# A change to a kernel

A Trainium2 kernel in Tile for eight cores. Each change is traced through the code before it is run; then its result is given, and at the end why.

## The inputs

From the reference program:

~~~python
kernel_name = 'mk_vit_tower_postln_d1_tok_img256_r4_409163'
~~~

The reference program's inputs, by name, type and shape, before any split over the cores:

~~~text
x: bfloat16 [8, 64, 128, 64]
L0_tok_W: bfloat16 [64, 1152]
L0_ffn_router_w: bfloat16 [8, 64]
L0_ffn_w1: bfloat16 [8, 64, 64]
L0_ffn_b1: bfloat16 [8, 64]
L0_ffn_w2: bfloat16 [8, 64, 64]
L0_ffn_b2: bfloat16 [8, 64]
~~~

## The kernel

This version passes the check below.

~~~python
import math
from contextlib import ExitStack
import numpy as np
import concourse.bass as bass
from concourse import mybir
from concourse.libnrt import PhysicalAddress
from concourse.replica_groups import get_dma_mask_from_physical, logical_to_physical_core_id
F32 = mybir.dt.float32
BF = mybir.dt.bfloat16
AF = mybir.ActivationFunctionType
OP = mybir.AluOpType
AX = mybir.AxisListType
ALL = [list(range(8))]
C = 64
NT = 8
E = 8
OW = 65
VW = 66
NORM_FLOOR = 1e-24
LN_EPS = 1e-5
LN_SHIFT = 24
SYM = (1, 2, 3)
def input_shard_spec():
    return {"x": (("core_a", "core_b", "hbm"), None, None, None)}
def bc(ap, n):
    k = len(ap.shape)
    return ap.unsqueeze(k).to_broadcast([*ap.shape, n])
def dft_rows():
    import ml_dtypes
    p, f = np.arange(16), np.arange(9)
    ang = 2 * np.pi * np.outer(f, p) / 16
    d = np.concatenate([np.cos(ang), -np.sin(ang)]) / 4.0
    hi = d.astype(ml_dtypes.bfloat16)
    lo = (d - hi.astype(np.float64)).astype(ml_dtypes.bfloat16)
    rows = np.zeros((4, 32, 2, 16), ml_dtypes.bfloat16)
    rows[:, :18, 0], rows[:, :18, 1] = hi, lo
    return rows.reshape(128, 32)
def route(arm, rank, sender=None):
    chip = arm.logical - arm.logical % 8
    src = arm.pa.phys if sender is None else logical_to_physical_core_id(chip + sender)
    dst = logical_to_physical_core_id(chip + rank)
    pa = PhysicalAddress.from_phys(dst)
    return {"pid": pa.pnc, "routing_id": pa.rid}, get_dma_mask_from_physical(src, dst)
def kernel(tc, ins, outs):
    nc = tc.nc
    x, W = ins["x"], ins["L0_tok_W"]
    rw, w1, b1, w2, b2 = (ins["L0_ffn_" + k] for k in ("router_w", "w1", "b1", "w2", "b2"))
    out = outs[0]
    dft = nc.inline_tensor(dft_rows(), name="dft_rows")
    with (
        tc.tile_pool(name="const", bufs=1) as cp,
        tc.tile_pool(name="work", bufs=1) as wp,
        tc.tile_pool(name="e", bufs=6) as ep,
        tc.tile_pool(name="pss", bufs=2, space=bass.MemoryType.PSUM) as pss,
        tc.tile_pool(name="pso", bufs=1, space=bass.MemoryType.PSUM) as pso,
    ):
        nc.scalar.preload_act_table_set("natural_log_exp_and_others")
        wr = cp.tile([128, 16, C], BF, name="wr")
        wv = W[:, :].rearrange("(g d) (r c) -> g r d c", g=4, c=C)
        dsb = cp.tile([128, 2, 16], BF, name="dsb")
        nc.gpsimd.dma_start(out=dsb[:].rearrange("p a b -> p (a b)"), in_=dft[:, :])
        for g in range(4):
            (nc.sync if g % 2 == 0 else nc.scalar).dma_start(out=wr[32 * g : 32 * g + 18], in_=wv[g])
        xt = wp.tile([128, 72, C], BF, name="xt")
        for a, b in ((0, 24), (24, 48), (48, 72)):
            bb = min(b, 64)
            nc.sync.dma_start(out=xt[0:64, a:b, :], in_=x[0, :, a:b, :])
            nc.scalar.dma_start(out=xt[64:128, a:bb, :], in_=x[0, :, 64 + a : 64 + bb, :])
        w1d = cp.tile([128, E, C], BF, name="w1d")
        w1v = w1[:, :, :].rearrange("e d h -> d e h")
        w2p = cp.tile([128, 4, C], BF, name="w2p")
        b2s = cp.tile([8, C], BF, name="b2s")
        b1r = cp.tile([4, 128], BF, name="b1r")
        rwr = cp.tile([8, 2, C], BF, name="rwr")
        warm = cp.tile([128, 512], BF, name="warm")
        nc.vector.memset(warm[:], 0.0)
        eps = cp.tile([128, 1], F32, name="eps")
        nc.vector.memset(eps[:], LN_EPS * 2.0**LN_SHIFT)
        shift = cp.tile([128, 1], F32, name="shift")
        nc.vector.memset(shift[:], 0.5 * LN_SHIFT * math.log(2.0))
        FW = NT * 128
        own = wp.tile([128, FW + NT * VW], BF, name="own")
        def features(block):
            return block[:, 0:FW].rearrange("p (t n) -> p t n", n=128)
        def values(block):
            return block[:, FW:].rearrange("p (t w) -> p t w", w=VW)
        ftd, vm = features(own), values(own)
        nc.vector.memset(vm[:, :, C : C + 1], 5.0)
        idt = cp.tile([128, 128], BF, name="idt")
        nc.gpsimd.memset(idt[:], 0.0)
        nc.gpsimd.affine_select(
            out=idt[:], in_=idt[:], compare_op=OP.not_equal, fill=1.0, base=0, pattern=[[-1, 128]], channel_multiplier=1
        )
        oacc = wp.tile([128, NT, OW], F32, name="oacc")
        nc.gpsimd.memset(oacc[:], 0.0)
        full = [wp.tile([128, 8, 4 * C], BF, name=f"full{b}") for b in range(2)]
        for b in range(2):
            nc.gpsimd.memset(full[b][:], 0.0)
        nc.gpsimd.dma_start(out=w1d[0:64], in_=w1v)
        nc.gpsimd.dma_start(out=w1d[64:128], in_=w1v)
        nc.gpsimd.dma_start(out=w2p[:], in_=w2[:, :, :].rearrange("(k e) h d -> (e h) k d", e=2))
        nc.gpsimd.dma_start(out=b2s[:], in_=b2[:, :])
        nc.gpsimd.dma_start(out=b1r[:], in_=b1[:, :].rearrange("(k e) h -> k (e h)", e=2))
        nc.gpsimd.dma_start(out=rwr[:, 0, :], in_=rw[:, :])
        nc.gpsimd.dma_start(out=rwr[:, 1, :], in_=rw[:, :])
        res2 = cp.tile([128, C], BF, name="res2")
        nc.gpsimd.tensor_add(out=res2[:], in0=idt[:, 0:64], in1=idt[:, 64:128])
        nc.gpsimd.tensor_scalar(out=res2[:], in0=res2[:], scalar1=2.0, scalar2=1.0, op0=OP.mult, op1=OP.mult)
        sel = cp.tile([8, E, C], BF, name="sel")
        nc.gpsimd.tensor_copy(sel[:], bc(idt[0:8, 0:8], C))
        def rsqrt(dst, src, bias=0.0):
            nc.scalar.activation(dst, src, AF.Ln, scale=float(2**LN_SHIFT), bias=bias)
            nc.scalar.activation(dst, dst, AF.Exp, scale=-0.5, bias=shift[:])
        h = wp.tile([128, NT, C], F32, name="h")
        f = wp.tile([128, NT, C], F32, name="f")
        ss = wp.tile([128, NT], F32, name="ss")
        rn = wp.tile([128, NT], F32, name="rn")
        mx = wp.tile([128, NT], F32, name="mx")
        negm = wp.tile([128, NT], F32, name="negm")
        em = wp.tile([128, NT], F32, name="em")
        sq = wp.tile([128, NT, C], F32, name="sq")
        vp = wp.tile([128, NT, OW], BF, name="vp")
        def ks(ap, hf):
            return ap.rearrange("p (a k) d -> p a k d", a=2)[:, :, 2 * hf : 2 * hf + 2]
        def ks2(ap, hf):
            return ap.rearrange("p (a k) -> p a k", a=2)[:, :, 2 * hf : 2 * hf + 2]
        def keep_warm(n, tag="ro"):
            wps = pso.tile([128, 512], F32, name="wps", tag=tag)
            for _ in range(n):
                nc.tensor.matmul(wps[:], lhsT=warm[:, 0:128], rhs=warm[:], start=True, stop=True)
        weff = cp.tile([128, 16, C], BF, name="weff")
        xq = wp.tile([128, 8, 9, C], BF, name="xq")
        def fold():
            psw = [pss.tile([128, 2, 512], F32, name="psw", tag="s") for _ in range(2)]
            for d in range(16):
                for part in range(2):
                    for g in range(4):
                        rows = slice(32 * g, 32 * g + 18)
                        nc.tensor.matmul(
                            psw[g // 2][0:64, g % 2, d * 16 : d * 16 + 16],
                            lhsT=wr[rows, d, :],
                            rhs=dsb[rows, part, :],
                            start=(part == 0),
                            stop=(part == 1),
                        )
            def keep(g2, hf, copy):
                src = psw[g2][0:64, :, 0:256].rearrange("c g (d p) -> c p g d", p=16)
                copy(weff[64 * hf : 64 * hf + 64, :, 32 * g2 : 32 * g2 + 32].rearrange("c p (g d) -> c p g d", g=2), src)
            keep(0, 0, nc.vector.tensor_copy)
            keep(1, 0, nc.scalar.copy)
            keep(1, 1, nc.scalar.copy)
            keep(0, 1, nc.scalar.copy)
        def regroup(m0, m1):
            if m1 == 9:
                nc.vector.tensor_copy(xt[64:128, 64:72, :], xt[64:128, 63:64, :].to_broadcast([64, 8, C]))
            nc.vector.tensor_copy(
                xq[:, :, m0:m1, :], xt[:, 8 * m0 : 8 * m1, :].rearrange("c (m q) v -> c q m v", q=8)
            )
        def embed(hf):
            psh = pss.tile([128, 2, 8, C], F32, name="psh", tag="s")
            for kk in range(2):
                for p in range(16):
                    for th in range(2):
                        rows = slice(th * 64, th * 64 + 64)
                        m0 = 2 * (2 * hf + kk) + p // 8
                        nc.tensor.matmul(
                            psh[:, th, kk, :],
                            lhsT=xq[rows, p % 8, m0 : m0 + 2, :].rearrange("c m v -> c (m v)"),
                            rhs=weff[rows, p, :],
                            start=(p == 0),
                            stop=(p == 15),
                        )
            return psh[:, :, 0:2, :]
        def square(hf, hp):
            nc.scalar.activation(ks(sq[:], hf), hp, AF.Square)
        def sums(hf):
            nc.vector.reduce_sum(out=ks2(ss[:], hf), in_=ks(sq[:], hf), axis=AX.X)
            nc.vector.tensor_scalar_max(ks2(ss[:], hf), ks2(ss[:], hf), NORM_FLOOR)
            rsqrt(ks2(rn[:], hf), ks2(ss[:], hf))
        def normalize(hf, hp):
            nc.vector.tensor_mul(ks(vm[:, :, 0:C], hf), hp, bc(ks2(rn[:], hf), C))
        def flip(hf):
            pst = pso.tile([128, 2, 2, 128], BF, name="pst", tag=("t", "y0")[hf])
            for th in range(2):
                for k in range(2):
                    for u in range(2):
                        nc.tensor.transpose(
                            pst[64 * u : 64 * u + 64, th, k, :], vm[:, 4 * th + 2 * hf + k, 0:C], idt[:]
                        )
            return pst
        def flipped(hf, pst):
            nc.vector.tensor_copy(
                ftd[:].rearrange("p (a k) d -> p a k d", a=2)[:, :, 2 * hf : 2 * hf + 2], pst[:]
            )
        got = [[wp.tile([128, 4 * OW], BF, name=f"got{b}{d}") for d in SYM] for b in range(2)]
        blocks = [wp.tile([128, FW + NT * VW], BF, name=f"block{d}") for d in range(1, 5)]
        fr, vr = [features(b) for b in blocks], [values(b) for b in blocks]
        shared = [ap[:] for ap in (*blocks, *got[0], *got[1], *full)]
        scope = ExitStack()
        cc = scope.enter_context(tc.collective(replica_groups=ALL, shared_outs=shared, sems=17))
        free = list(cc.sems)
        def exchange(*messages):
            sems = [free.pop(0) for _ in messages]
            for arm in tc.SwitchCoreId([mybir.EngineType.Pool], n=128):
                me = arm.logical % 8
                for sem, (away, dst, src) in zip(sems, messages):
                    target, mask = route(arm, (me + away) % 8)
                    cc.remote_dma(dst, src, remote_sem=sem, dma_engine_mask=mask, **target)
                for sem, (away, dst, _) in zip(sems, messages):
                    _, mask = route(arm, me, (me - away) % 8)
                    cc.wait_inc(sem, bin(mask).count("1"), acquire=[dst])
        def gather():
            messages = [(7, part_[0], part_[1]) for part_ in ((blocks[0][:, p], own[:, p]) for p in (slice(0, FW), slice(FW, FW + NT * VW)))]
            messages += [(8 - d, blocks[d - 1][:], own[:]) for d in (4, 2, 3)]
            exchange(*messages)
        negm4 = wp.tile([128, NT], F32, name="negm4")
        em4 = wp.tile([128, NT], F32, name="em4")
        vp4 = wp.tile([128, NT, OW], BF, name="vp4")
        ysave = [wp.tile([128, 4, OW], F32, name=f"ysave{d}") for d in SYM]
        part = [[wp.tile([128, 4 * OW], BF, name=f"part{b}{d}") for d in SYM] for b in range(2)]
        units, state, groups = [], {}, {}
        class Sums:
            def __init__(self, tag, c, members, close=None, more=0):
                self.tag, self.c, self.close = tag, c, close
                self.count, self.total, self.y = 0, 8 * len(members) + more, None
                for n in members:
                    groups[n] = self
            def add(self, o, lhsT, rhs):
                if self.y is None:
                    self.bank = pso.tile([128, 512], F32, name=self.tag, tag=self.tag)
                    self.y = self.bank[:, 0 : 4 * OW].rearrange("p (o w) -> p o w", w=OW)
                out = self.y[:].rearrange("p o w -> p (o w)") if o is None else self.y[:, o, :]
                nc.tensor.matmul(
                    out,
                    lhsT=lhsT,
                    rhs=rhs,
                    start=(self.count == 0),
                    stop=(self.count >= self.total - 4),
                    skip_group_check=True,
                )
                self.count += 1
                if self.count == self.total and self.close is not None:
                    self.close(self.y)
        def unit(d, t, c):
            units.append((d, ((t, c), (t + 1, c))))
            return len(units) - 1
        def qk(n):
            if n is None:
                return
            d, blocks = units[n]
            sc = pss.tile([128, 1024], F32, name="sc", tag="s")
            row, col = (fr[3] if d == 4 else ftd), (fr[d - 1] if d in SYM else ftd)
            for u, (t, c) in enumerate(blocks):
                rows = slice(64 * u, 64 * u + 64)
                nc.tensor.matmul(
                    sc[:, 512 * u : 512 * u + 512],
                    lhsT=row[rows, t, :],
                    rhs=col[rows, 4 * c : 4 * c + 4, :].rearrange("p q t -> p (q t)"),
                    start=True,
                    stop=True,
                )
            e = ep.tile([128, NT, 128], BF, name="e")
            ef = e[:].rearrange("p c t -> p (c t)")
            bias = negm4 if d == 4 else negm
            for u, (t, c) in enumerate(blocks):
                cols = slice(512 * u, 512 * u + 512)
                nc.scalar.activation(ef[:, cols], sc[:, cols], AF.Exp, bias=bias[:, t : t + 1])
            state[n] = [e, None]
        def columns(n):
            d, blocks = units[n]
            e = state[n][0]
            for u, (t, c) in enumerate(blocks):
                for o in range(4):
                    groups[n].add(o, e[:, 4 * u + o, :], (vp4 if d == 4 else vp)[:, t, :])
        def turn(n):
            e = state[n][0]
            tp = pso.tile([128, NT, 128], BF, name="tp", tag="t")
            for c in range(NT):
                nc.tensor.transpose(tp[:, c, :], e[:, c, :], idt[:])
            et = ep.tile([128, NT, 128], BF, name="et")
            nc.vector.tensor_copy(et[:], tp[:])
            state[n][1] = et
        late = []
        def rows_():
            if not late:
                return
            d, blocks = units[late[0]]
            et = state[late.pop()][1]
            ro = pso.tile([128, 2, OW], F32, name="ro", tag="ro")
            for u, (t, c) in enumerate(blocks):
                for o in range(4):
                    nc.tensor.matmul(
                        ro[:, u, :],
                        lhsT=et[:, 4 * u + o, :],
                        rhs=vr[d - 1][:, 4 * c + o, 0:OW],
                        start=(u == 0 and o == 0),
                        stop=(o == 3),
                        skip_group_check=True,
                    )
            for u, (t, c) in enumerate(blocks):
                nc.vector.scalar_tensor_tensor(
                    out=oacc[:, t, :], in0=ro[:, u, :], scalar=em[:, t : t + 1], in1=oacc[:, t, :], op0=OP.mult, op1=OP.add
                )
        def work(n):
            if units[n][0] in SYM:
                turn(n)
                rows_()
                columns(n)
                late.append(n)
            else:
                columns(n)
                rows_()
        def run(pairs, after, hooks):
            for i, (a, b) in enumerate(pairs):
                nxt = pairs[i + 1] if i + 1 < len(pairs) else after
                def hook(place):
                    for step in hooks.get((i, place), ()):
                        step()
                together = units[a][0] in SYM and units[b][0] in SYM
                qk(nxt[0])
                hook(0)
                if together:
                    qk(nxt[1])
                    turn(a)
                    rows_()
                    columns(a)
                    columns(b)
                    late.append(a)
                    hook(1)
                    turn(b)
                    rows_()
                    late.append(b)
                else:
                    work(a)
                    hook(1)
                    qk(nxt[1])
                    hook(2)
                    work(b)
                hook(3)
        b1t = cp.tile([128, 4], F32, name="b1t")
        rwt = cp.tile([128, 8], BF, name="rwt")
        u = wp.tile([128, NT, C], F32, name="u")
        hl = wp.tile([128, NT, 2, C], BF, name="hl")
        stat6 = wp.tile([128, NT, 6], F32, name="stat6")
        mv = wp.tile([128, NT, 2], F32, name="mv")
        rstd = wp.tile([128, NT], F32, name="rstd")
        ht = [wp.tile([128, 512], BF, name=f"ht{b}") for b in range(2)]
        g = [wp.tile([128, 4, 512], BF, name=f"g{b}") for b in range(2)]
        g2 = [wp.tile([128, 4, 512], BF, name=f"g2{b}") for b in range(2)]
        top = wp.tile([128, NT, 8], F32, name="top")
        pr = wp.tile([128, NT, E], F32, name="pr")
        keep = wp.tile([128, NT, E], F32, name="keep")
        tot = wp.tile([128, NT], F32, name="tot")
        two = wp.tile([128, NT], F32, name="two")
        comb = wp.tile([128, NT, E], BF, name="comb")
        ct = [wp.tile([8, 512], BF, name=f"ct{b}") for b in range(2)]
        cen = wp.tile([128, NT, C], F32, name="cen")
        zo = wp.tile([128, 2, 4 * C], BF, name="zo")
        half = [slice(0, 4), slice(4, 8)]
        def small_weights():
            pt = pso.tile([128, 1024], BF, name="pt", tag="ro")
            nc.tensor.transpose(pt[:, 0:4], b1r[:], idt[0:4, 0:4])
            nc.tensor.transpose(pt[:, 4:12], rwr[:].rearrange("e r d -> e (r d)"), idt[0:8, 0:8])
            nc.vector.tensor_copy(b1t[:], pt[:, 0:4])
            nc.vector.tensor_copy(rwt[:], pt[:, 4:12])
        def send(b):
            exchange(*[(d, got[b][d - 1][:], part[b][d - 1][:]) for d in SYM])
        def combine(b, add):
            for d in SYM:
                add(None, idt[:], got[b][d - 1][:])
        def collect(b, y):
            nc.vector.tensor_add(out=oacc[:, half[b], :], in0=oacc[:, half[b], :], in1=y[:])
        def blend(b, y, first=0, last=4):
            for t in range(first, last + 1):
                if t < last:
                    k = 4 * b + t
                    nc.vector.scalar_tensor_tensor(
                        out=u[:, k], in0=f[:, k], scalar=y[:, t, C : C + 1], in1=y[:, t, 0:C], op0=OP.mult, op1=OP.add
                    )
                if t > first:
                    k = 4 * b + t - 1
                    nc.vector.scalar_tensor_tensor(
                        out=sq[:, k],
                        in0=u[:, k],
                        scalar=1.0,
                        in1=u[:, k],
                        op0=OP.mult,
                        op1=OP.mult,
                        accum_out=ss[:, k : k + 1],
                    )
                if t == 3:
                    least(b, y)
        def least(b, y):
            s = half[b]
            nc.vector.tensor_scalar(out=two[:, s], in0=y[:, :, C], scalar1=1.0, scalar2=1.0, op0=OP.mult, op1=OP.mult)
            nc.vector.scalar_tensor_tensor(
                out=two[:, s], in0=two[:, s], scalar=NORM_FLOOR, in1=two[:, s], op0=OP.mult, op1=OP.mult
            )
        def floor(b):
            s = half[b]
            nc.vector.tensor_max(ss[:, s], ss[:, s], two[:, s])
        def spreads(src, b, first=0, last=4):
            for t in range(first, last):
                nc.vector.bn_stats(out=stat6[:, 4 * b + t, :], in_=src[:, t, :])
        def moments(b):
            for t in range(4 * b, 4 * b + 4):
                nc.vector.bn_aggr(out=mv[:, t, :], in_=stat6[:, t, :])
        def stats(src, b):
            spreads(src, b)
            moments(b)
        def residual(b):
            for t in range(4 * b, 4 * b + 4):
                nc.vector.scalar_tensor_tensor(
                    out=u[:, t], in0=u[:, t], scalar=rn[:, t : t + 1], in1=h[:, t], op0=OP.mult, op1=OP.add
                )
        def center(src, b, eng=nc.vector):
            s = half[b]
            eng.tensor_sub(out=cen[:, s], in0=src, in1=mv[:, s, 0:1].to_broadcast([128, 4, C]))
        def scale_rows(b):
            s = half[b]
            nc.vector.tensor_mul(hl[:, s, 0, :], cen[:, s], bc(rstd[:, s], C))
            for t in range(4 * b, 4 * b + 4):
                nc.vector.scalar_tensor_tensor(
                    out=hl[:, t, 1, :],
                    in0=cen[:, t],
                    scalar=rstd[:, t : t + 1],
                    in1=hl[:, t, 0, :],
                    op0=OP.mult,
                    op1=OP.subtract,
                )
        def tokens(b):
            psx = pso.tile([128, 4, 128], BF, name="psx", tag="t")
            for t in range(4):
                nc.tensor.transpose(psx[:, t, :], hl[:, 4 * b + t].rearrange("p r d -> p (r d)"), idt[:])
            nc.vector.tensor_copy(
                ht[b][:].rearrange("p (t a v) -> p t a v", a=2, v=C),
                psx[:].rearrange("p t w -> p (t w)").rearrange("p (a t v) -> p t a v", a=2, v=C),
            )
        def route_in(b):
            s = half[b]
            if b == 0:
                psl = spare.bank[:, 4 * OW : 4 * OW + 4 * E].rearrange("p (t e) -> p t e", e=E)
            else:
                psl = pso.tile([128, 4, E], F32, name="psl", tag="ro")[:]
            for t in range(4):
                nc.tensor.matmul(
                    psl[:, t, :],
                    lhsT=ht[b][:, t * 128 : t * 128 + 128],
                    rhs=rwt[:],
                    start=(b == 1),
                    stop=True,
                    skip_group_check=True,
                )
            for t in range(4):
                nc.vector.max(out=top[:, 4 * b + t, :], in_=psl[:, t, :])
            nc.vector.tensor_sub(out=pr[:, s], in0=psl, in1=top[:, s, 0:1].to_broadcast([128, 4, E]))
            nc.vector.tensor_tensor(
                out=keep[:, s], in0=psl, in1=top[:, s, 1:2].to_broadcast([128, 4, E]), op=OP.is_ge
            )
        def route_exp(b):
            nc.scalar.activation(pr[:, half[b]], pr[:, half[b]], AF.Exp)
        def route_out(b):
            s = half[b]
            nc.vector.tensor_mul(keep[:, s], keep[:, s], pr[:, s])
            nc.vector.reduce_sum(out=tot[:, s], in_=pr[:, s], axis=AX.X)
            nc.vector.reduce_sum(out=two[:, s], in_=keep[:, s], axis=AX.X)
        def route_end(b):
            s = half[b]
            nc.vector.scalar_tensor_tensor(
                out=two[:, s], in0=tot[:, s], scalar=1e-12, in1=two[:, s], op0=OP.mult, op1=OP.max
            )
            nc.vector.reciprocal(two[:, s], two[:, s])
            nc.vector.tensor_mul(comb[:, s], keep[:, s], bc(two[:, s], E))
        def route_turn(b):
            psc = pso.tile([8, 4, 128], BF, name="psc", tag="t")
            for t in range(4):
                nc.tensor.transpose(psc[:, t, :], comb[:, 4 * b + t, :], idt[:])
            return psc
        def route_keep(b, psc):
            nc.vector.tensor_copy(ct[b][:], psc[:].rearrange("p t w -> p (t w)"))
        def hidden_in(b, kk):
            psg = pss.tile([128, 2, 512], F32, name="psg", tag="s")
            for i in range(2):
                k = 2 * kk + i
                nc.tensor.matmul(
                    psg[:, i, :],
                    lhsT=w1d[:, 2 * k : 2 * k + 2, :].rearrange("d e h -> d (e h)"),
                    rhs=ht[b][:],
                    start=True,
                    stop=True,
                )
            return psg
        def hidden_out(b, kk, psg, steps):
            for i in steps:
                k = 2 * kk + i
                nc.scalar.activation(g[b][:, k, :], psg[:, i, :], AF.Gelu, bias=b1t[:, k : k + 1])
        pb = [wp.tile([128, 4, 512], BF, name=f"pb{b}") for b in range(2)]
        def spread(b, kk, tags=None):
            if tags is None:
                psb = pss.tile([128, 2, 512], F32, name="psb", tag="s")
                dst = [psb[:, i, :] for i in range(2)]
            else:
                dst = [pso.tile([128, 512], F32, name="psb1", tag=tag)[:] for tag in tags]
            for i in range(2):
                k = 2 * kk + i
                nc.tensor.matmul(
                    dst[i],
                    lhsT=sel[:, 2 * k : 2 * k + 2, :].rearrange("d e h -> d (e h)"),
                    rhs=ct[b][:],
                    start=True,
                    stop=True,
                )
            return dst
        def keep_weights(b, kk, psb, i):
            nc.scalar.copy(pb[b][:, 2 * kk + i, :], psb[i])
        def weigh(b, k, eng, psb=None):
            src = pb[b][:, k, :] if psb is None else psb[k % 2]
            eng.tensor_mul(g2[b][:, k, :], g[b][:, k, :], src)
        def second(b, psy, steps):
            for n in steps:
                left, right = (
                    (g2[b][:, n], w2p[:, n, :]) if n < 4 else ((ht[b], res2[:]) if n == 4 else (ct[b], b2s[:]))
                )
                for t in range(4):
                    nc.tensor.matmul(
                        psy[:, t, :],
                        lhsT=left[:, t * 128 : t * 128 + 128],
                        rhs=right,
                        start=(n == 4 and t == 0),
                        stop=(n == steps[-1]),
                        skip_group_check=True,
                    )
        def final(b, eng):
            eng.tensor_mul(zo[:, b].rearrange("p (t d) -> p t d", d=C), cen[:, half[b]], bc(rstd[:, half[b]], C))
        expo = cp.tile([128, 4], F32, name="expo")
        nc.gpsimd.memset(expo[:], -0.5)
        def power(b):
            s = half[b]
            nc.gpsimd.tensor_scalar(
                out=rstd[:, s], in0=mv[:, s, 1], scalar1=LN_EPS, scalar2=1.0, op0=OP.add, op1=OP.mult
            )
            nc.gpsimd.tensor_tensor(out=rstd[:, s], in0=rstd[:, s], in1=expo[:], op=OP.pow)
        with tc.manual_schedule(
            engines={
                mybir.EngineType.PE,
                mybir.EngineType.Activation,
                mybir.EngineType.DVE,
                mybir.EngineType.Pool,
            }
        ):
            keep_warm(8)
            fold()
            regroup(0, 3)
            regroup(3, 6)
            keep_warm(4)
            hp0 = embed(0)
            regroup(6, 9)
            hp1 = embed(1)
            keep_warm(5)
            square(0, hp0)
            square(1, hp1)
            sums(0)
            sums(1)
            normalize(0, hp0)
            pst0 = flip(0)
            normalize(1, hp1)
            keep_warm(1)
            pst1 = flip(1)
            flipped(0, pst0)
            nc.vector.tensor_mul(mx[:], ss[:], rn[:])
            flipped(1, pst1)
            nc.vector.scalar_tensor_tensor(
                out=negm[:], in0=mx[:], scalar=-1.0, in1=rn[:], op0=OP.mult, op1=OP.mult
            )
            nc.vector.tensor_copy(vm[:, :, C + 1 : C + 2], negm[:].unsqueeze(2))
            nc.scalar.copy(ks(h[:], 0), hp0)
            nc.scalar.copy(ks(h[:], 1), hp1)
            keep_warm(3)
            nc.scalar.activation(em[:], negm[:], AF.Exp, scale=-1.0)
            nc.vector.tensor_mul(vp[:], vm[:, :, 0:OW], bc(em[:], OW))
            gather()
            t2 = (0, 2, 4, 6)
            light0 = [unit(0, t, 0) for t in t2] + [unit(4, t, 0) for t in t2]
            light1 = [unit(0, t, 1) for t in t2] + [unit(4, t, 1) for t in t2]
            Sums("y1", 0, light0, close=lambda y: collect(0, y))
            last = Sums("y1", 1, light1, more=5)
            def keep_second(d):
                return lambda y: nc.vector.tensor_copy(ysave[d - 1][:], y[:])
            def first_part(d):
                return lambda y: nc.vector.tensor_copy(part[0][d - 1][:], y[:].rearrange("p o w -> p (o w)"))
            def second_part(d):
                if d == 3:
                    return lambda y: nc.vector.tensor_copy(part[1][d - 1][:], y[:].rearrange("p o w -> p (o w)"))
                return lambda y: nc.vector.tensor_add(
                    out=part[1][d - 1][:],
                    in0=y[:].rearrange("p o w -> p (o w)"),
                    in1=ysave[d - 1][:].rearrange("p o w -> p (o w)"),
                )
            up = {d: [unit(d, t, 1) for t in (0, 2)] for d in SYM}
            left = {d: [unit(d, t, 0) for t in t2] for d in SYM}
            down = {d: [unit(d, t, 1) for t in (4, 6)] for d in SYM}
            for d in SYM:
                Sums("y0", 0, left[d], close=first_part(d))
            for d in (1, 2):
                Sums("y0", 1, up[d], close=keep_second(d))
                spare = Sums("y0", 1, down[d], close=second_part(d))
            Sums("y0", 1, up[3] + down[3], close=second_part(3))
            sym0 = up[1] + left[1] + up[2] + left[2] + left[3] + up[3]
            sym1 = down[3] + down[1] + down[2]
            pairs = [(light0[0], light0[1])]
            pairs += list(zip(light0[2:], sym0[:6]))
            pairs += list(zip(sym0[6::2], sym0[7::2]))
            p2 = len(pairs)
            pairs += list(zip(light1[:6], sym1))
            pairs += [(light1[6], light1[7])]
            def opposite():
                small_weights()
                nc.vector.tensor_copy(negm4[:], vr[3][:, :, C + 1])
                nc.scalar.activation(em4[:], negm4[:], AF.Exp, scale=-1.0)
                nc.vector.tensor_mul(vp4[:], vr[3][:, :, 0:OW], bc(em4[:], OW))
            def scaled():
                nc.vector.tensor_mul(f[:], h[:], bc(rn[:], C))
                nc.vector.tensor_scalar(out=f[:], in0=f[:], scalar1=0.8, scalar2=1.0, op0=OP.mult, op1=OP.mult)
            def combine_first():
                y = pso.tile([128, 4, OW], F32, name="yc", tag="y1")
                for d in SYM:
                    nc.tensor.matmul(
                        y[:].rearrange("p o w -> p (o w)"),
                        lhsT=idt[:],
                        rhs=got[0][d - 1][:],
                        start=(d == SYM[0]),
                        stop=(d == SYM[-1]),
                    )
                collect(0, y)
            s0 = half[0]
            psg = [None, None]
            def start_hidden(kk):
                psg[kk] = hidden_in(0, kk)
            hooks = {
                (0, 0): [scaled],
                (0, 1): [lambda: keep_warm(1)],
                (0, 3): [lambda: keep_warm(1)],
                (1, 1): [lambda: keep_warm(1)],
                (1, 3): [opposite],
                (p2 - 2, 3): [lambda: send(0)],
                (p2 - 1, 1): [combine_first],
                (p2 - 1, 3): [lambda: blend(0, oacc[:, half[0]], 0, 2)],
                (p2, 3): [
                    lambda: blend(0, oacc[:, half[0]], 2, 4),
                    lambda: floor(0),
                    lambda: nc.gpsimd.tensor_tensor(out=rn[:, s0], in0=ss[:, s0], in1=expo[:], op=OP.pow),
                ],
                (p2 + 1, 3): [lambda: residual(0)],
                (p2 + 2, 3): [
                    lambda: stats(u[:, s0], 0),
                    lambda: power(0),
                    lambda: center(u[:, s0], 0),
                ],
                (p2 + 3, 3): [lambda: scale_rows(0)],
                (p2 + 5, 0): [lambda: tokens(0)],
                (p2 + 5, 1): [lambda: route_in(0)],
                (p2 + 5, 2): [lambda: route_exp(0)],
                (p2 + 5, 3): [lambda: send(1)],
                (p2 + 6, 0): [lambda: start_hidden(0), lambda: route_out(0)],
                (p2 + 6, 1): [lambda: route_end(0), lambda: start_hidden(1)],
            }
            qk(pairs[0][0])
            qk(pairs[0][1])
            keep_warm(4)
            run(pairs, (None, None), hooks)
            hidden_out(0, 0, psg[0], (0, 1))
            hidden_out(0, 1, psg[1], (0, 1))
            nc.scalar.preload_act_table_set("natural_log_exp_and_others")
            s1 = half[1]
            split = [wp.tile([128, 4 * OW], BF, name=f"split{i}") for i in range(2)]
            rows = oacc[:, s1].rearrange("p t w -> p (t w)")
            nc.vector.tensor_copy(split[0][:], rows)
            nc.vector.tensor_sub(out=split[1][:], in0=rows, in1=split[0][:])
            psc0 = route_turn(0)
            route_keep(0, psc0)
            psb00 = spread(0, 0, ("y0", "ro"))
            for part_ in split:
                last.add(None, idt[:], part_[:])
            combine(1, last.add)
            psb01 = spread(0, 1)
            keep_warm(2, "y0")
            y = last.y[:]
            weigh(0, 0, nc.vector, psb00)
            blend(1, y)
            floor(1)
            rsqrt(rn[:, s1], ss[:, s1])
            weigh(0, 1, nc.vector, psb00)
            keep_weights(0, 1, psb01, 0)
            keep_weights(0, 1, psb01, 1)
            weigh(0, 2, nc.gpsimd)
            weigh(0, 3, nc.gpsimd)
            residual(1)
            stats(u[:, s1], 1)
            rsqrt(rstd[:, s1], mv[:, s1, 1], bias=eps[:])
            center(u[:, s1], 1)
            psy0 = pso.tile([128, 4, C], F32, name="psy0", tag="y1")
            second(0, psy0, (4, 5, 0, 1))
            keep_warm(4, "y0")
            second(0, psy0, (2,))
            keep_warm(2, "y0")
            second(0, psy0, (3,))
            scale_rows(1)
            spreads(psy0[:], 0, 0, 3)
            tokens(1)
            keep_warm(2, "y0")
            spreads(psy0[:], 0, 3, 4)
            moments(0)
            power(0)
            route_in(1)
            psg10 = hidden_in(1, 0)
            psg11 = hidden_in(1, 1)
            route_exp(1)
            center(psy0[:], 0)
            final(0, nc.gpsimd)
            hidden_out(1, 0, psg10, (0, 1))
            hidden_out(1, 1, psg11, (0, 1))
            route_out(1)
            route_end(1)
            keep_warm(1, "y0")
            psc = route_turn(1)
            route_keep(1, psc)
            psy1 = pso.tile([128, 4, C], F32, name="psy1", tag="y0")
            second(1, psy1, (4,))
            keep_warm(1)
            psb10 = spread(1, 0, ("ro", "t"))
            psb11 = spread(1, 1)
            second(1, psy1, (5,))
            weigh(1, 0, nc.vector, psb10)
            weigh(1, 1, nc.vector, psb10)
            keep_weights(1, 1, psb11, 1)
            nc.scalar.preload_act_table_set("natural_log_exp_and_others")
            weigh(1, 2, nc.vector, psb11)
            weigh(1, 3, nc.vector)
            second(1, psy1, (0, 1, 2, 3))
            stats(psy1[:], 1)
            rsqrt(rstd[:, s1], mv[:, s1, 1], bias=eps[:])
            center(psy1[:], 1)
            final(1, nc.vector)
        for arm in tc.SwitchCoreId([mybir.EngineType.Pool], n=128):
            me = arm.logical % 8
            target, mask = route(arm, 0)
            total = sum(bin(route(arm, 0, r)[1]).count("1") for r in range(8))
            for b in range(2):
                cc.remote_dma(full[b][:, me, :], zo[:, b], remote_sem=free[b], dma_engine_mask=mask, **target)
            if me == 0:
                for b in range(2):
                    cc.wait_inc(free[b], total, acquire=[full[b][:]])
        scope.close()
        ov = out[:, :, :].rearrange("b (v h a t) d -> h a v b (t d)", v=64, h=2, a=2)
        for b in range(2):
            for a in range(2):
                eng = nc.sync if a == 0 else nc.scalar
                eng.dma_start(out=ov[b, a], in_=full[b][a * 64 : a * 64 + 64])
~~~

## The check

Each version is built for the chip and then run in the instruction-level simulator with its race detector on. The run must end, and the outputs must be finite and agree with the reference within bounds. A version can fail by a data race, a semaphore race, a deadlock, NaN or inf, wrong values, a read of memory that it has not written, or a refusal by the build. The simulator fills memory that was never written with NaN and refuses most reads of bytes that still belong to an earlier tile. Tile gives a tile its slot at its first write; tiles of one tag take their slots in the order in which the code first writes them, while other ready work may be reordered; a deadlock over slots is found when the kernel is built.

## Change 1, to the kernel above

~~~diff
--- before.py
+++ after.py
@@ -106,8 +106,6 @@
         res2 = cp.tile([128, C], BF, name="res2")
         nc.gpsimd.tensor_add(out=res2[:], in0=idt[:, 0:64], in1=idt[:, 64:128])
         nc.gpsimd.tensor_scalar(out=res2[:], in0=res2[:], scalar1=2.0, scalar2=1.0, op0=OP.mult, op1=OP.mult)
-        sel = cp.tile([8, E, C], BF, name="sel")
-        nc.gpsimd.tensor_copy(sel[:], bc(idt[0:8, 0:8], C))
         def rsqrt(dst, src, bias=0.0):
             nc.scalar.activation(dst, src, AF.Ln, scale=float(2**LN_SHIFT), bias=bias)
             nc.scalar.activation(dst, dst, AF.Exp, scale=-0.5, bias=shift[:])
@@ -472,12 +470,12 @@
             nc.vector.reciprocal(two[:, s], two[:, s])
             nc.vector.tensor_mul(comb[:, s], keep[:, s], bc(two[:, s], E))
         def route_turn(b):
-            psc = pso.tile([8, 4, 128], BF, name="psc", tag="t")
+            psc = pso.tile([8, 4, 128], BF, name="psc", tag=("t", "y1")[b])
             for t in range(4):
                 nc.tensor.transpose(psc[:, t, :], comb[:, 4 * b + t, :], idt[:])
             return psc
-        def route_keep(b, psc):
-            nc.vector.tensor_copy(ct[b][:], psc[:].rearrange("p t w -> p (t w)"))
+        def route_keep(b, psc, copy):
+            copy(ct[b][:], psc[:].rearrange("p t w -> p (t w)"))
         def hidden_in(b, kk):
             psg = pss.tile([128, 2, 512], F32, name="psg", tag="s")
             for i in range(2):
@@ -503,13 +501,15 @@
                 dst = [pso.tile([128, 512], F32, name="psb1", tag=tag)[:] for tag in tags]
             for i in range(2):
                 k = 2 * kk + i
-                nc.tensor.matmul(
-                    dst[i],
-                    lhsT=sel[:, 2 * k : 2 * k + 2, :].rearrange("d e h -> d (e h)"),
-                    rhs=ct[b][:],
-                    start=True,
-                    stop=True,
-                )
+                for t in range(4):
+                    nc.tensor.matmul(
+                        dst[i][:, t * 128 : t * 128 + 128],
+                        lhsT=bc(comb[:, 4 * b + t, 2 * k : 2 * k + 2], C),
+                        rhs=idt[:],
+                        start=(t == 0),
+                        stop=True,
+                        skip_group_check=True,
+                    )
             return dst
         def keep_weights(b, kk, psb, i):
             nc.scalar.copy(pb[b][:, 2 * kk + i, :], psb[i])
@@ -676,32 +676,31 @@
             rows = oacc[:, s1].rearrange("p t w -> p (t w)")
             nc.vector.tensor_copy(split[0][:], rows)
             nc.vector.tensor_sub(out=split[1][:], in0=rows, in1=split[0][:])
-            psc0 = route_turn(0)
-            route_keep(0, psc0)
-            psb00 = spread(0, 0, ("y0", "ro"))
             for part_ in split:
                 last.add(None, idt[:], part_[:])
+            psc0 = route_turn(0)
+            route_keep(0, psc0, nc.vector.tensor_copy)
             combine(1, last.add)
+            psb00 = spread(0, 0, ("y0", "ro"))
             psb01 = spread(0, 1)
-            keep_warm(2, "y0")
-            y = last.y[:]
-            weigh(0, 0, nc.vector, psb00)
+            y = last.y
             blend(1, y)
             floor(1)
             rsqrt(rn[:, s1], ss[:, s1])
-            weigh(0, 1, nc.vector, psb00)
+            weigh(0, 0, nc.vector, psb00)
+            keep_weights(0, 0, psb00, 1)
             keep_weights(0, 1, psb01, 0)
             keep_weights(0, 1, psb01, 1)
-            weigh(0, 2, nc.gpsimd)
-            weigh(0, 3, nc.gpsimd)
+            for k in range(1, 4):
+                weigh(0, k, nc.gpsimd)
             residual(1)
             stats(u[:, s1], 1)
             rsqrt(rstd[:, s1], mv[:, s1, 1], bias=eps[:])
             center(u[:, s1], 1)
             psy0 = pso.tile([128, 4, C], F32, name="psy0", tag="y1")
-            second(0, psy0, (4, 5, 0, 1))
+            second(0, psy0, (4, 5, 0))
             keep_warm(4, "y0")
-            second(0, psy0, (2,))
+            second(0, psy0, (1, 2))
             keep_warm(2, "y0")
             second(0, psy0, (3,))
             scale_rows(1)
@@ -722,21 +721,18 @@
             route_out(1)
             route_end(1)
             keep_warm(1, "y0")
-            psc = route_turn(1)
-            route_keep(1, psc)
             psy1 = pso.tile([128, 4, C], F32, name="psy1", tag="y0")
             second(1, psy1, (4,))
-            keep_warm(1)
             psb10 = spread(1, 0, ("ro", "t"))
+            psc = route_turn(1)
             psb11 = spread(1, 1)
-            second(1, psy1, (5,))
+            route_keep(1, psc, nc.scalar.copy)
+            nc.scalar.preload_act_table_set("natural_log_exp_and_others")
             weigh(1, 0, nc.vector, psb10)
             weigh(1, 1, nc.vector, psb10)
-            keep_weights(1, 1, psb11, 1)
-            nc.scalar.preload_act_table_set("natural_log_exp_and_others")
             weigh(1, 2, nc.vector, psb11)
-            weigh(1, 3, nc.vector)
-            second(1, psy1, (0, 1, 2, 3))
+            weigh(1, 3, nc.vector, psb11)
+            second(1, psy1, (0, 1, 5, 2, 3))
             stats(psy1[:], 1)
             rsqrt(rstd[:, s1], mv[:, s1, 1], bias=eps[:])
             center(psy1[:], 1)
~~~

### Trace

1. The diff, hunk by hunk.
- `sel` and its Pool copy are removed.
- `route_turn` puts `psc` in PSUM tag "t" for b=0 and "y1" for b=1. `route_keep` takes a `copy` function.
- `spread` replaces one K=8 matmul per `i` (from `sel` and `ct`) by four K=128 matmuls, with `lhsT=bc(comb[...], C)` and `rhs=idt[:]`, 128 columns each.
- First tail hunk: the `split` adds go ahead of `route_turn(0)`. `psb00` (tags "y0", "ro") moves behind `combine(1, last.add)`. `keep_warm(2, "y0")` goes and `y = last.y`. `weigh(0, 0)` moves behind `floor(1)`. `pb[0][:, 1]` is now written by ScalarE, and Pool weighs k=1..3. `second(0, ...)` is regrouped.
- Second tail hunk: `psc` is turned between the two spreads and copied by ScalarE. `keep_warm(1)` on "ro" goes, `weigh(1, 3)` reads PSUM, and the steps are reordered to (4), (0, 1, 5, 2, 3).

2. Does anything still name `sel`? Its only reader was the old `lhsT=sel[:, 2 * k : 2 * k + 2, :]`, which is replaced. `idt` stays and is built in the prologue. Nothing dangles.

3. Is the new matmul the same function? A matmul computes lhsT.T @ rhs. For b=0, t=0, k=0, lhsT[p, (e, h)] = comb[p, 0, e] with e in 0..1 and h in 0..63, so 128 stationary columns. With the identity as rhs, out[(e, h), n] = comb[n, 0, e]. The old form gave ct[e, n], which is the transpose of comb, for the same (e, h) rows. For t=3 the columns are 384..511; for b=1, kk=1, i=1, t=3 it reads comb[:, 7, 6:8]. Rows and tokens agree with `g[b][:, k, :]`, and the values are the same bf16 numbers, each multiplied by 1 and added to zeros.

4. Is the operand legal? `bc(comb[:, 4b+t, 2k:2k+2], C)` has shape [128, 2, 64] with steps (1, 0). The partitions come from dim 0 and the later dims are element steps, which is the form the Trainium skill's SBUF page describes for a TensorE operand: one start and step/count pairs. Every earlier matmul in this kernel hands over a merged 2-D lhsT, so the printed lines do not show the builder taking three dims. The column product is 128, which equals the output's partitions, and K is 128 on both sides. The Trainium skill gives a 3-D operand for DoubleRow and allows column steps from -1,023 to 1,024 for fast weight load, zero included. It states no refusal of a zero inner step. This remains a residual risk, not a finding.

5. Do the written bits work out? `start=(t == 0)` clears the whole bank × quadrants, as the Trainium skill's PSUM page states, and writes columns 0..127. For t=1..3 start is false; those columns' bits are clear, so each matmul overwrites. Each `dst[i]` is its own bank: either a [128, 512] fp32 tile, or one 2 KiB half of `psb`. The two `i` loops run one after another in different banks, so no second start lands in an open group. `stop=True` before t=1 carries `skip_group_check=True`, and last_mm has no effect on hardware. This closes by the columns being disjoint.

6. Does the `last` group keep its count? light1 has 8 units of 8 matmuls, 64, plus `more=5`: 2 split and 3 combine, total 69. The start was at count 0. Between the split adds and the combine only transposes into "t" run, which is another bank, so the bits in "y1" stay set. `close` is None. `last.y` is already the view `self.bank[:, 0 : 4 * OW].rearrange(...)`, so dropping `[:]` leaves the shape [128, 4, 65].

7. Do the "y0" and "ro" slots free for `psb00`? "y0" last held `spare.bank`, whose extra columns `psl` are read by VectorE in `route_in(0)`, at hook (p2+5, 1). Its close is a VectorE read inside `run`. "ro" last held a `ro` tile, read in `rows_`. All these reads come earlier in the VectorE order. The next "y0" is `keep_warm(4, "y0")`, which needs `weigh(0, 0)`; VectorE does that after `floor(1)`, which needs only `last.y`. `second(0, psy0, (4, 5, 0))` ahead of it waits on the same things. The next "ro" is `psl` of `route_in(1)`, after the ScalarE copy `keep_weights(0, 0, psb00, 1)`. No cycle.

8. Can moving `psb00` behind the combine hang? The combine needs `got[1]`, from `send(1)` at (p2+5, 3), on Pool. That send needs `part[1]`, written by closes before it. Pool's weighs come after the send, so Pool does not wait on a spread first. ScalarE has `hidden_out(0, ...)`, then `rsqrt(rn)` behind `floor(1)`, then the copies. PE's `spread(0, 1)` needs a slot of "s", freed by `hidden_out(0, 0)`. All edges point forward.

9. Who writes `pb[0]` before Pool reads it? k=1 comes from `keep_weights(0, 0, psb00, 1)` at index 2·0+1; k=2 and 3 come from the `psb01` copies. `weigh(0, k, nc.gpsimd)` reads `pb[0][:, k]` and `g[0]`, both SBUF, so Pool never touches PSUM. `second(0, ...)` consumes 4, 5, 0, then 1, 2, then 3, each once, with the start on n=4, t=0.

10. Is `pb[1]` now a tile nobody writes? Yes, and nobody reads it either, since `weigh(1, k)` always passes a `psb`. The passing code already has such a tile: `ysave[2]` is never used, because the c=1 group of d=3 closes through `second_part(3)` alone. A slot comes at first write, so this is harmless.

11. Does `psc` in "y1" collide with `psy0`? The last readers of `psy0` are its `spreads` and `center(psy0[:], 0)`, on VectorE ahead of `route_end(1)`, which produces the `comb` that the transpose reads. `psc` is 4·128·2 = 1024 bytes, one bank. "t" for `psb10` last held `psx` of `tokens(1)`, read by VectorE earlier. "ro" held `psl`, read in `route_in(1)`. "s" for `psb11` needs `psg10` released, which `hidden_out(1, 0)` does first.

12. Is `ct[1]` written before use? `nc.scalar.copy` fills it after `route_turn(1)`; `second` reaches n=5 after n=0 and 1, and Tile's dependency orders it. ScalarE queues the copy behind the `hidden_out` calls and ahead of the table preload; the Trainium skill says copy is in every set, so the Gelu set serves. PE's n=0 waits on `weigh(1, 0)`, which waits only on `psb10` and `g[1]`. n=2 and 3 read `g2[1]` written from `psb11`, one PSUM input per VectorE instruction, as allowed.

13. Does psy1's group survive the interleaving? It sits in "y0" with its start at n=4, t=0; the spreads use "ro", "t" and "s" and the transposes "y1". No other start touches its bank before `stats(psy1[:], 1)`. All of n=0..5 are added once.

14. Weighing: slots, counts, write-before-read and values all close. The riskiest access is the broadcast `comb` as stationary operand; the AP rule of step 4 and the disjoint columns under `start=(t == 0)` close it as far as the printed lines go. The leftover doubt is a builder refusal of that 3-D operand. The forecast is a pass.

Verdict before the run: it passes the check (chance of passing: 83 in 100).

### Result

The version was refused by the build.

~~~text
AssertionError: matmul: the stationary operand (lhsT) lowers to [[64, 128], [1, 2], [0, 64]], which must be a [K, M] pattern with exactly one free dimension (got 3 dims including the partition dim); slice or rearrange lhsT so its free dims merge (the compiler back end: "RHS AP can only have one free dimension")
~~~

## Trying a fix

The message refuses the `lhsT` of the new matmul in `spread`. Its [64, 128] is the partition dim: `comb` holds NT * E = 64 elements a row, over 128 partitions. [1, 2] is the slice `2 * k : 2 * k + 2`, and [0, 64] is what `bc(..., C)` adds. Steps 1 and 0 cannot merge into one run of 128, so two free dims remain where one is required. Step 4 of the trace left this open as a residual risk. The other printed `lhsT` operands are plain or merge. A repair has to supply the weights of each matmul as one free dimension. Repeating `comb` in SBUF once per half, in `route_end`, gives adjacent columns that merge, and keeps the K=128 matmuls against `idt`; restoring `sel` would undo the change.

~~~diff
--- before.py
+++ after.py
@@ -352,4 +352,5 @@
         two = wp.tile([128, NT], F32, name="two")
         comb = wp.tile([128, NT, E], BF, name="comb")
+        wide = wp.tile([128, NT, E, C], BF, name="wide")
         ct = [wp.tile([8, 512], BF, name=f"ct{b}") for b in range(2)]
         cen = wp.tile([128, NT, C], F32, name="cen")
@@ -470,4 +471,5 @@
             nc.vector.reciprocal(two[:, s], two[:, s])
             nc.vector.tensor_mul(comb[:, s], keep[:, s], bc(two[:, s], E))
+            nc.vector.tensor_copy(wide[:, s], bc(comb[:, s], C))
         def route_turn(b):
             psc = pso.tile([8, 4, 128], BF, name="psc", tag=("t", "y1")[b])
@@ -505,5 +507,5 @@
                     nc.tensor.matmul(
                         dst[i][:, t * 128 : t * 128 + 128],
-                        lhsT=bc(comb[:, 4 * b + t, 2 * k : 2 * k + 2], C),
+                        lhsT=wide[:, 4 * b + t, 2 * k : 2 * k + 2, :].rearrange("p e c -> p (e c)"),
                         rhs=idt[:],
                         start=(t == 0),
~~~

The slice of `wide` has steps 64 and 1 over counts 2 and 64, which merge into 128 adjacent elements. The copy moves bf16 unchanged and follows `comb` on VectorE, before either spread, so it adds no cycle. The new tile takes 8 KiB per partition; the printed tiles come to roughly 140 KiB of about 208, so space should hold. What remains is a fault that the refusal hid, such as a slot or a written bit in the reordered tail. Chance of passing: 88 in 100.

The patched version passed the check.

The run confirms that the operand taken from `wide` builds and that the rest of change 1 passes; the patched version was not run on a chip. The patch cures the fault for the check. It gives up reading `comb` directly: each half needs one more VectorE copy ahead of its spreads, and `wide` takes 8 KiB per partition. No run tested the other hunks alone.

## Why change 1 failed

Two free dimensions with counts above one merge only when the outer step equals the inner step times the inner count. In the refused operand the product is 0 × 64 = 0, while the outer step is 1. The rule of one free dimension comes from the message, which quotes the compiler back end. Before the change `sel` held the repeated values in memory, so the same slice had steps 64 and 1, and 64 = 1 × 64.

On a chip. The build refuses this version, so no program exists and nothing reaches a chip.

The trace in hindsight. Step 4 printed the deciding shape, "[128, 2, 64] with steps (1, 0)", and noted that every earlier `lhsT` was merged to 2-D. It then called the doubt "a residual risk, not a finding" because no refusal of a zero inner step was known. It had also seen that no printed line shows the builder taking three dims, which is what the message refuses, but it weighed the doubt by the absence of a rule against the zero step. The access-pattern rule that it cited concerns partitions in dim 0 and does not license several free dims for a stationary operand.

The code hinted at the limit: `sel[...]`, `w1d[...]` and `xq[...]` are each rearranged to two dims before use as `lhsT`. Testing the outer step against the inner step times the inner count would have shown that this operand could not be brought to that form.

Step 14 named a builder refusal as the leftover doubt but still let the rule of step 4 close the access and forecast a pass; that rule does not close it. The deciding steps that hold are 3 and 5: the patched version keeps the values and the columns, banks and start flags that they argue about. Steps 6 to 13 concern lines that the patched version keeps, and its run is consistent with them.

To carry over. When a change makes a broadcast or otherwise multi-dimensional view the stationary operand of an ordinary matmul (not DoubleRow, which takes a 3-D operand), write its step and count pairs and test whether the free dims merge into one: two free dims with counts above one merge only when the outer step equals the inner step times the inner count. Where they do not merge, the build refuses the operand; a copy that holds the repeated values in memory merges.
